# A change to a kernel

A Trainium2 kernel in raw Bass. Each change is traced through the code before it is run; then its result is given, and at the end why.

## The inputs

From the reference program:

~~~python
kernel_name = 'mk_seq_preln_d1_jaxref_r8_221f88'
~~~

The reference program's inputs, by name, type and shape:

~~~text
L0_attn_x: float32 [4, 1024, 128]
L0_attn_dn_g: float32 [128]
L0_attn_dn_b: float32 [128]
L0_attn_gates_w: float32 [128, 384]
L0_attn_gates_b: float32 [384]
L0_attn_lr_w: float32 [128, 1]
L0_attn_lr_b: float32 [1]
L0_attn_out_w: float32 [128, 128]
L0_attn_out_b: float32 [128]
L0_attn_mn_g: float32 [128]
L0_attn_mn_b: float32 [128]
L0_attn_w1: float32 [128, 128]
L0_attn_b1: float32 [128]
L0_attn_w2: float32 [128, 128]
L0_attn_b2: float32 [128]
L0_ffn_gate_w: float32 [8, 128]
L0_ffn_expert_w: float32 [8, 128, 128]
~~~

## The kernel

This version passes the check below. Parts that the changes do not touch are left out, as marked.

~~~python
from contextlib import ExitStack
import concourse.bass as bass
from concourse import mybir
P = 128
Q = 32
EPS = 1e-5
ALU = mybir.AluOpType
ACT = mybir.ActivationFunctionType
AX_X = mybir.AxisListType.X
AX_XY = mybir.AxisListType.XY
F32 = mybir.dt.float32
I32 = mybir.dt.int32
# ... lines 13 to 19 left out
):
    NS, L, C = x.shape
    E, F, _ = expert_w.shape
    T = L // P
    NB = P // Q
    TN = T * NS
    NG = 2
    TG = T // NG
    GN = TG * NS
    VW = C + 1
# ... lines 30 to 34 left out
    ALL, LOW, HIGH = (0, 1, 2, 3), (0, 1), (2, 3)
# ... lines 36 to 40 left out
    with ExitStack() as ctx:
        def sb(name, shape, dtype=F32):
            return ctx.enter_context(nc.sbuf_tensor(name, shape, dtype))
        def sem(name):
            return ctx.enter_context(nc.semaphore(name))
        ps = ctx.enter_context(nc.psum_tensor("ps", [P, 8, 512], F32))
        def tiles(bank):
            return ps[:, bank, :].rearrange("p (n c) -> p n c", n=NS)
        def rows(t):
            return t.rearrange("p n c -> p (n c)")
        ident = sb("ident", [P, P])
        cent = sb("cent", [P, P])
        epsc, onec = sb("epsc", [P, 1]), sb("onec", [P, 1])
        oner = sb("oner", [1, P])
# ... lines 55 to 61 stand in the diff
        cols = sb("cols", [P, 8])
        dng, dnb, mng, mnb, b1c, bkc, dgb, kb = [cols[:, j:j + 1] for j in range(8)]
        gw = sb("gw", [E, C])
        gwT = sb("gwT", [P, E])
        ew = sb("ew", [P, E, C])
        ewT, ewC = sb("ewT", [P, E, F]), sb("ewC", [P, E * F + E])
        COLS = (slice(0, 2 * F), slice(2 * F, 5 * F + E), slice(5 * F + E, 8 * F + E))
        x_all = sb("x_all", [P, T, NS, C])
        h_all = sb("h_all", [P, T, NS, C])
        xnT_all = sb("xnT_all", [P, T, NS, P])
        kT_all = sb("kT_all", [P, T, NS, P])
        k_all = sb("k_all", [P, T, NS, C])
        v_all = sb("v_all", [P, T, NS, VW])
        gg_all = sb("gg_all", [P, T, NS, P])
        tt_all = sb("tt_all", [P, T, NS, P])
# ... lines 77 to 91 left out
        dT_all = [sb(f"dT_all{g}", [P, GN, Q]) for g in range(NG)]
# ... lines 93 to 96 left out
        sm = sb("sm", [P, NS, C])
        xh = h_all
        mm, mw, gn = gg_all[:, 0], gg_all[:, 1], gg_all[:, 2]
# ... lines 100 to 103 left out
        sel = [kT_all[:, 2], kT_all[:, 3]]
        mx = [sb(f"mx{s}", [P, NS]) for s in range(2)]
        mask = [sb(f"mask{s}", [P, NS, E], I32) for s in range(2)]
        x_loaded = [sem(f"x_loaded{t}") for t in range(T)]
        x_half = sem("x_half")
        g_loaded, k_loaded, v_loaded, w_loaded, e_loaded = (sem("g_loaded"), sem("k_loaded"), sem("v_loaded"),
                                                            sem("w_loaded"), sem("e_loaded"))
# ... lines 111 to 117 stand in the diff
        rr_done, nb_done = sem("rr_done"), sem("nb_done")
        xh_pool, xh_act, xh_dve, xT_mm, xnT_ready = (sem("xh_pool"), sem("xh_act"), sem("xh_dve"), sem("xT_mm"),
                                                     sem("xnT_ready"))
        kT_mm, kT_ready, v_mm, v_ready = sem("kT_mm"), sem("kT_ready"), sem("v_mm"), sem("v_ready")
        k_mm, k_ready, g_mm, g_ready = sem("k_mm"), sem("k_ready"), sem("g_mm"), sem("g_ready")
# ... lines 123 to 127 left out
        prep_mm, prep_ready = sem("prep_mm"), sem("prep_ready")
        tt_act, tt_dve = sem("tt_act"), sem("tt_dve")
# ... lines 130 to 132 left out
        yb_ready, zb_ready, t12_ready = [[sem(f"{name}_ready{g}") for g in range(2)] for name in ("yb", "zb", "t12")]
        ks_mm, rv_ready, w_mm, w_ready, lrw_ready = (sem("ks_mm"), sem("rv_ready"), sem("w_mm"), sem("w_ready"),
                                                     sem("lrw_ready"))
        s_mm, s_ready, m_mm = sem("s_mm"), sem("s_ready"), sem("m_mm")
        h_dve, h_pool, xb2_ready = sem("h_dve"), sem("h_pool"), sem("xb2_ready")
        lrw_last, mm_ready, mw_mm, gn_mm = sem("lrw_last"), sem("mm_ready"), sem("mw_mm"), sem("gn_mm")
        mw_ready, gn_ready = [[sem(f"{name}_ready{pair}") for pair in range(2)] for name in ("mw", "gn")]
# ... lines 140 to 147 left out
        ex_mm, picked, default_set, scaled, added, last_added, stored = (
            sem("ex_mm"), sem("picked"), sem("default_set"), sem("scaled"), sem("added"), sem("last_added"), sem("stored"))
# ... lines 150 to 162 left out
        def earlier(eng, semaphore, value):
            if value > 0:
                eng.wait_ge(semaphore, value)
        def joined(eng, pair, t):
            if t > TG:
                eng.wait_ge(pair[1], t - TG)
            elif t > 0:
                eng.wait_ge(pair[0], t)
        def diagonal(t):
            return t[:, :, :].rearrange("p a b -> p (a b)")[:, 0:Q * Q:Q + 1]
        def span(of):
            return slice(of[0], of[-1] + 1)
        def upto(t, of):
            return NS * t + of[-1] + 1
        def by_block(t, g, r, b, lo=0, hi=TG):
            return t[r, TG * g + lo:TG * g + hi, :, Q * b:Q * b + Q].rearrange("p t n c -> p (t n) c")
# ... lines 179 to 181 left out
        def _(sp):
            sp.dma_start(x_all[:, 0, 0:2], x_v[:, 0, 0:2]).then_inc(x_loaded[0], 16)
            sp.dma_start(x_all[:, 0, 2:4], x_v[:, 0, 2:4]).then_inc(x_half, 16)
            for t in range(1, T):
                sp.dma_start(x_all[:, t], x_v[:, t]).then_inc(x_loaded[t], 16)
            for dst, src in ((wall[:, 0:C], gates_w[:, 0:C]), (wall[:, 2 * C:3 * C], gates_w[:, 2 * C:3 * C]),
                             (wall[:, 3 * C:3 * C + 1], lr_w), (ball[:, 0:3 * C], gates_b.unsqueeze(0)),
                             (ball[:, 3 * C:3 * C + 1], lr_b.unsqueeze(0))):
# ... lines 190 to 196 stand in the diff
            for t in range(T):
                if t == TG - 1:
                    continue
                sp.wait_ge(g_ready, t + 1)
                for b in LOW if t == TG - 2 else range(NB):
                    r = slice(Q * b, Q * b + Q)
                    sp.dma_start(gd[t // TG][r, t % TG * NS:t % TG * NS + NS, :],
                                 gg_all[r, t, :, Q * b:Q * b + Q]).then_inc(gd_sent[t // TG], 16)
            sp.wait_ge(tt_clear, 2)
            for g in range(NG):
                sp.wait_ge(dT_done, g + 1)
                def turned(b):
                    r = slice(Q * b, Q * b + Q)
                    return by_block(tt_all, g, r, b, 1), dT_all[g][r, NS:GN]
                def plain(b):
                    r = slice(Q * b, Q * b + Q)
                    return by_block(da_all, g, r, b, 1), d_all[g][r, NS:GN]
                for (dst, src), sent in ((turned(1), odd_sent), (turned(3), odd_sent), (plain(0), even_sent),
                                         (turned(2), even_sent), (plain(1), rest_sent), (turned(0), rest_sent)):
                    sp.dma_start(dst, src).then_inc(sent[g], 16)
# ... lines 217 to 224 stand in the diff
        @block.gpsimd
        def _(pool):
            nc.gpsimd.memset(ident[:], 0.0).then_inc(zeroed, 1)
# ... lines 228 to 241 left out
            last.then_inc(tt_clear, 1)
            for t in range(1, T):
                pool.wait_ge(rr_done, PART[t] + 1)
                for n in XH_POOL[t]:
                    nc.gpsimd.tensor_scalar(xh[:, t, n], x_all[:, t, n], mv[:, 0, t, n, 0:1], rr[:, t, 1, n:n + 1],
                                            ALU.subtract, ALU.mult).then_inc(xh_pool, 1)
            pool.wait_ge(g_loaded, 16 * 2)
            pool.wait_ge(v_loaded, 16 * 5)
            nc.gpsimd.tensor_scalar(bmean[:], dnb.broadcast_to([P, P]), 1.0 / C, None, ALU.mult).then_inc(scaled_w, 1)
            for of in (slice(0, C), slice(2 * C, 3 * C + 1)):
# ... lines 252 to 257 stand in the diff
                    last = nc.gpsimd.tensor_scalar(h_all[:, t, n], x_all[:, t, n], mv[:, 0, t, n, 0:1], rr[:, t, 0, n:n + 1],
                                                   ALU.subtract, ALU.mult)
                last.then_inc(h_pool, 1)
            def xb2_(t):
                pool.wait_ge(h_pool, t + 1)
                pool.wait_ge(h_dve, t + 1)
                nc.gpsimd.tensor_tensor(x_all[:, t], x_all[:, t], b2s[:, :].unsqueeze(1).broadcast_to([P, NS, C]),
                                        ALU.add).then_inc(xb2_ready, 1)
            def xb_(t, of=ALL):
                pool.wait_ge(h2_ready, upto(t, of))
                pool.wait_ge(xb2_ready, t + 1)
                nc.gpsimd.tensor_tensor(x_all[:, t, span(of)], x_all[:, t, span(of)], h_all[:, t, span(of)],
# ... lines 270 to 276 stand in the diff
            xb_(0, HIGH)
            xb_(1)
            for t in range(T):
                if TG <= t + 2 < T:
                    xb2_(t + 2)
                if t + 2 < T:
# ... lines 283 to 288 stand in the diff
            for dst, src in ((dng, dn_g.unsqueeze(1)), (dnb, dn_b.unsqueeze(1))):
                act.dma_start(dst, src).then_inc(g_loaded, 16)
            act.dma_start(bkc, gates_b[C:2 * C].unsqueeze(1)).then_inc(k_loaded, 16)
# ... lines 292 to 295 left out
            def xh_(t):
                act.wait_ge(nb_done, PART[t] + 1)
                for n in XH_ACT[t]:
                    nc.scalar.activation(xh[:, t, n], x_all[:, t, n], ACT.Identity, bias=nb[:, t, 1, n:n + 1],
                                         scale=rr[:, t, 1, n:n + 1]).then_inc(xh_act, 1)
            def xnT_(t):
                act.wait_ge(xT_mm, t + 1)
                nc.scalar.activation(rows(xnT_all[:, t]), ps[:, 0, :], ACT.Identity, bias=onec[:, 0:1]).then_inc(xnT_ready, 1)
            def kT_(t):
                act.wait_ge(kT_mm, t + 1)
                nc.scalar.activation(rows(kT_all[:, t]), ps[:, 1, :], ACT.Identity, bias=kb).then_inc(kT_ready, 1)
            def k_(t):
                act.wait_ge(k_mm, t + 1)
                nc.scalar.copy(rows(k_all[:, t]), ps[:, 4 + t // TG, :]).then_inc(k_ready, 1)
            def gg_(t):
                act.wait_ge(g_mm, t + 1)
                if t in (TG - 2, TG - 1):
                    for b in (3,) if t == TG - 2 else (2, 3):
                        r = slice(Q * b, Q * b + Q)
                        last = nc.scalar.copy(gd[0][r, t * NS:t * NS + NS, :], tiles(2 + t % 2)[r, :, Q * b:Q * b + Q])
                    last.then_inc(gd_act, 1)
                if t == TG - 1:
                    act.wait_ge(gd_copied, 1)
                nc.scalar.copy(rows(gg_all[:, t]), ps[:, 2 + t % 2, :]).then_inc(g_ready, 1)
# ... lines 320 to 326 stand in the diff
            root(0)
            xh_(0)
# ... lines 329 to 354 left out
            def prep(j):
# ... lines 356 to 363 left out
                elif j == 4:
                    nc.scalar.copy(ewC[:, 0:2 * F], ps[:, PREP_BANK[j], 0:2 * F])
                    last = nc.scalar.copy(ewC[:, 2 * F + E:4 * F + E], ps[:, PREP_BANK[j], 2 * F:4 * F])
                else:
                    last = nc.scalar.copy(ewC[:, 4 * F + E:8 * F + E], ps[:, PREP_BANK[j], :])
                last.then_inc(prep_ready, 1)
# ... lines 370 to 381 stand in the diff
            def yb(t):
                act.wait_ge(yb_mm, t + 1)
                nc.scalar.copy(yT[t % 2][2 * Q:3 * Q].rearrange("p n c -> p (n c)"),
                               ps[2 * Q:3 * Q, 7, 0:NS * Q]).then_inc(yb_ready[0], 1)
# ... lines 386 to 395 left out
            def y64_(t):
                act.wait_ge(y64_mm, t + 1)
                nc.scalar.copy(rows(y64[t % 2][:, :, :]), ps[0:2 * Q, 7, 0:2 * NS * Q]).then_inc(y64_ready, 1)
            def t12(t):
                act.wait_ge(t12_mm, t + 1)
                nc.scalar.mul(tt_all[0:2 * Q, t, :, 2 * Q:4 * Q],
                              ps[0:2 * Q, 7, 2 * NS * Q:4 * NS * Q].rearrange("p (n c) -> p n c", n=NS),
                              -1.0).then_inc(t12_ready[0], 1)
            def rv0(n):
                act.wait_ge(nk_done, 1)
                act.wait_ge(v_ready, 1)
                nc.scalar.mul(rv[:, n], v_all[:, 0, n, 0:C], nk[0][:, n:n + 1]).then_inc(rv_ready, 1)
            act.wait_ge(wv_mm, 1)
            nc.scalar.copy(wvc[:], ps[:, 6, 0:VW]).then_inc(wv_ready, 1)
# ... lines 410 to 416 left out
            v_(2)
            prep(2)
            k_(5)
            v_(3)
            prep(3)
# ... lines 422 to 436 stand in the diff
            t12(0)
            zb(1)
            def w_(t, n):
                act.wait_ge(w_mm, t * NS + n + 1)
                nc.scalar.copy(ww[t % 2][:, n, 0:C], ps[:, n, C:2 * C]).then_inc(w_ready, 1)
# ... lines 442 to 486 stand in the diff
                nc.scalar.mul(ww[t % 2][:, n, C:2 * C], ps[:, n, C:2 * C], v_all[:, t, n, C:VW]).then_inc(lrw_ready, 1)
            for pair, of in enumerate((LOW, HIGH)):
                act.wait_ge(m_mm, pair + 1)
                nc.scalar.copy(mm[:, span(of)], ps[:, 4 + pair, :].rearrange("p (n c) -> p n c", n=2)[:, :, C:2 * C]
# ... lines 491 to 498 stand in the diff
                                     bias=epsc[:, 0:1]).then_inc(hsd_done, len(of))
            def xroot(t):
                act.wait_ge(xmv_done, t + 1)
                nc.scalar.activation(sd2[:, 1, t], mv[:, 2, t, :, 1], ACT.Sqrt, bias=epsc[:, 0:1]).then_inc(xsd_done, 1)
            def tn_(t, of):
                act.wait_ge(hnb_done, upto(t, of))
                earlier(act, tT_mm, NS * (t - 1))
                for n in of:
                    nc.scalar.activation(tn[t % 2][:, n], h_all[:, t, n], ACT.Identity, bias=nb2[:, t, n:n + 1],
                                         scale=rr2[:, 0, t, n:n + 1]).then_inc(tn_ready, 1)
            def tT_(t, of=ALL, bank=1):
                act.wait_ge(tT_mm, upto(t, of))
                earlier(act, hid_mm, NS * (t - 1))
                nc.scalar.activation(rows(tT[t % 2][:, span(of)]), rows(tiles(bank)[:, span(of)]), ACT.Identity, bias=mnb,
                                     scale=mng).then_inc(tT_ready, len(of))
            def hid_(t, of=ALL, bank=2):
                act.wait_ge(hid_mm, upto(t, of))
                earlier(act, out_mm, NS * (t - 1))
                nc.scalar.activation(rows(hid[t % 2][:, span(of)]), rows(tiles(bank)[:, span(of)]), ACT.Relu,
                                     bias=b1c).then_inc(hid_ready, len(of))
            def x1T_(t, of=ALL, bank=1):
                act.wait_ge(x1T_mm, upto(t, of))
                nc.scalar.copy(rows(x1T[t % 2][:, span(of)]), rows(tiles(bank)[:, span(of)])).then_inc(x1T_ready, len(of))
            def default(t, pair):
                i = 2 * t + pair
# ... lines 524 to 533 stand in the diff
            tn_(0, LOW)
            hroot(0, HIGH)
            prep(4)
            tT_(0, LOW)
            tn_(0, HIGH)
            hid_(0, LOW)
            tT_(0, HIGH, 6)
            hroot(1)
            prep(5)
            hid_(0, HIGH, 7)
            tn_(1, LOW)
            x1T_(0, LOW)
# ... lines 546 to 555 stand in the diff
                if t + 1 < T:
                    hid_(t + 1)
                if t + 2 < T:
# ... lines 559 to 568 stand in the diff
            for t in range(5):
                last = nc.vector.memset(tt_all[:, t], 0.0)
            last.then_inc(tt_clear, 1)
            dve.wait_ge(ident_ready, 1)
            nc.vector.tensor_reduce(pm[:], ident[:, :].rearrange("p (b q t) -> p q b t", b=NB, q=2), AX_XY,
                                    ALU.add).then_inc(pm_ready, 1)
            def stats(j):
# ... lines 576 to 590 left out
                nc.vector.tensor_scalar(ab[:, lo:hi, 1], mv[:, 0, lo:hi, :, 1], 1.0 + EPS, EPS * EPS, ALU.mult,
                                        ALU.add).then_inc(ab_done, 1)
# ... lines 593 to 601 left out
            def xh_(t):
                dve.wait_ge(rr_done, PART[t] + 1)
                for n in XH_DVE[t]:
                    nc.vector.tensor_scalar(xh[:, t, n], x_all[:, t, n], mv[:, 0, t, n, 0:1], rr[:, t, 1, n:n + 1],
                                            ALU.subtract, ALU.mult).then_inc(xh_dve, 1)
# ... lines 607 to 616 left out
            nc.vector.tensor_tensor(kb, ps[:, 5, 0:1], bkc, ALU.add).then_inc(kb_ready, 1)
# ... lines 618 to 632 left out
            def prepare(g):
                if g == 0:
                    dve.wait_ge(gd_sent[0], 16 * (NB * (TG - 2) + len(LOW)))
# ... lines 636 to 646 left out
                for lo, hi in ((0, 12), (12, Q - 1)):
                    nc.vector.tensor_tensor(lts[:, lo:hi, lo + 1:Q], lt[:, lo:hi, lo + 1:Q],
                                            rd[:, lo + 1:Q].unsqueeze(1).broadcast_to([P, hi - lo, Q - 1 - lo]),
                                            ALU.mult).then_inc(elim, 1)
# ... lines 651 to 653 left out
                for q in range(2):
                    nc.vector.tensor_scalar(flat[:, KW * q:KW * q + (KW - 1) * (2 * KW + 1) + 1:2 * KW + 1], rd[:, q:Q:2],
                                            pm[:, q:q + 1], None, ALU.mult).then_inc(elim, 1)
            def eliminate(g, start, stop):
                done = ELIM * g + 4 + sum(2 * len(parts(j)) for j in range(start))
                sub_at = [done, done]
                for j in range(start, stop):
                    w, halves = j // 2 + 1, parts(j)
                    mul_at, mul = [0, 0], {}
                    for half, lo, hi in halves:
                        mul[half] = prod[:, half, 0:(hi - lo) * w].rearrange("p (i k) -> p i k", k=w)
                        dve.wait_ge(elim, sub_at[half])
                        nc.vector.tensor_tensor(mul[half], lts[:, j, lo:hi].unsqueeze(2).broadcast_to([P, hi - lo, w]),
                                                xi[g][:, j, 0:w].unsqueeze(1).broadcast_to([P, hi - lo, w]),
                                                ALU.mult).then_inc(elim, 1)
                        done += 1
                        mul_at[half] = done
                    for half, lo, hi in halves:
                        dve.wait_ge(elim, mul_at[half])
                        nc.vector.tensor_tensor(xi[g][:, lo:hi, 0:w], xi[g][:, lo:hi, 0:w], mul[half],
                                                ALU.subtract).then_inc(elim, 1)
                        done += 1
                        sub_at[half] = done
                    sub_at[1] = max(sub_at)
# ... lines 678 to 685 left out
            def place(g):
                dve.wait_ge(tt_clear, 2)
# ... lines 688 to 691 left out
                nc.vector.tensor_copy(by_block(da_all, g, slice(Q, 2 * Q), 1, 0, 1), d_all[g][Q:2 * Q, 0:NS]).then_inc(tt_dve, 1)
# ... lines 693 to 695 left out
            def yb(t):
                dve.wait_ge(yb_mm, t + 1)
                nc.vector.tensor_copy(yT[t % 2][2 * Q:3 * Q].rearrange("p n c -> p (n c)"),
                                      ps[2 * Q:3 * Q, 7, 0:NS * Q]).then_inc(yb_ready[1], 1)
            def zb(t):
                dve.wait_ge(zb_mm, t + 1)
                nc.vector.tensor_scalar(tt_all[2 * Q:3 * Q, t, :, 3 * Q:4 * Q],
                                        ps[2 * Q:3 * Q, 7, NS * Q:2 * NS * Q].rearrange("p (n c) -> p n c", n=NS), -1.0, None,
                                        ALU.mult).then_inc(zb_ready[1], 1)
            def t12(t):
                dve.wait_ge(t12_mm, t + 1)
                nc.vector.tensor_scalar(tt_all[0:2 * Q, t, :, 2 * Q:4 * Q],
                                        ps[0:2 * Q, 7, 2 * NS * Q:4 * NS * Q].rearrange("p (n c) -> p n c", n=NS), -1.0, None,
                                        ALU.mult).then_inc(t12_ready[1], 1)
            def rv_(t, n):
                at = t % TG * NS + n
                dve.wait_ge(ks_mm, (t - 1) * NS + n + 1)
                nc.vector.scalar_tensor_tensor(rv[:, n], v_all[:, t, n, 0:C], nk[t // TG][:, at:at + 1], ps[:, n, 0:C],
                                               ALU.mult, ALU.subtract).then_inc(rv_ready, 1)
# ... lines 715 to 719 left out
            def rv_all(t):
                for n in range(NS):
                    rv_(t, n)
            prepare(0)
            eliminate(0, 0, 14)
            norms(0)
            eliminate(0, 14, Q - 1)
            plain_(0)
# ... lines 728 to 738 stand in the diff
            turned(1)
            rv_all(3)
            place(1)
            yb(TG)
# ... lines 743 to 757 stand in the diff
                nc.vector.tensor_scalar(ww[t % 2][:, n, C:2 * C], ps[:, n, C:2 * C], v_all[:, t, n, C:VW], None,
# ... lines 759 to 766 stand in the diff
                dve.wait_ge(h_dve, t + 1)
                nc.vector.tensor_tensor(h_all[:, t, span(of)], tiles(bank)[:, span(of)], h_all[:, t, span(of)],
                                        ALU.add).then_inc(h2_ready, len(of))
            def hstats(t, of=ALL):
# ... lines 771 to 779 left out
            def hscale(t, of=ALL):
                dve.wait_ge(hsd_done, upto(t, of))
                nc.vector.reciprocal(rr2[:, 0, t, span(of)], sd2[:, 0, t, span(of)]).then_inc(hrr_done, len(of))
            def hbias(t, of=ALL):
                dve.wait_ge(hrr_done, upto(t, of))
                nc.vector.scalar_tensor_tensor(nb2[:, t, span(of)], mv[:, 1, t, span(of), 0], -1.0, rr2[:, 0, t, span(of)],
                                               ALU.mult, ALU.mult).then_inc(hnb_done, len(of))
            def x1_(t, of=ALL, bank=2):
                dve.wait_ge(out_mm, upto(t, of))
                dve.wait_ge(xb_ready, upto(t, of))
                nc.vector.tensor_tensor(x_all[:, t, span(of)], tiles(bank)[:, span(of)], x_all[:, t, span(of)],
                                        ALU.add).then_inc(x1_ready, len(of))
            def xstats(t, of):
                dve.wait_ge(x1_ready, upto(t, of))
                for n in of:
                    last = nc.vector.bn_stats(st[:, 2, t, n], x_all[:, t, n])
                last.then_inc(xst_done, len(of))
            def xaggr(t):
                dve.wait_ge(xst_done, NS * (t + 1))
                for n in range(NS):
                    last = nc.vector.bn_aggr(mv[:, 2, t, n], st[:, 2, t, n])
                last.then_inc(xmv_done, 1)
            def xscale(t):
                dve.wait_ge(xsd_done, t + 1)
                nc.vector.reciprocal(rr2[:, 1, t], sd2[:, 1, t]).then_inc(xrr_done, 1)
# ... lines 805 to 813 left out
            def pick(t, pair, j):
# ... lines 815 to 819 left out
                else:
                    dve.wait_ge(picked, (E - 1) * i + j)
                if e == 5:
                    dve.wait_ge(ex_mm, 3 * i + 3)
                nc.vector.copy_predicated(
                    sel[t % 2][:, n], mask[t % 2][:, n, E - 1 - e].unsqueeze(2).broadcast_to([P, 2, F]),
                    expert(e)).then_inc(picked, 1)
# ... lines 827 to 835 left out
            hscale(0, HIGH)
            hbias(0, HIGH)
            hstats(1)
            haggr(1)
            x1_(0, LOW)
            hscale(1)
# ... lines 842 to 847 stand in the diff
                nxt, ahead, far = t + 1 < T, t + 2 < T, t + 3 < T
                if ahead:
                    hscale(t + 2)
                choose(t, 0)
# ... lines 852 to 865 stand in the diff
                    x1_(t + 1)
# ... lines 867 to 875 stand in the diff
                pick(t, 1, 6)
                if far:
                    hstats(t + 3)
# ... lines 879 to 890 stand in the diff
                for n in of:
                    last = nc.tensor.transpose(tiles(bank)[:, n], src(n), ident[:])
                last.then_inc(ready, by)
            def four(bank, lhsT, rhs, ready, of=ALL, by=1):
                for n in of:
                    last = nc.tensor.matmul(tiles(bank)[:, n], lhsT(n), rhs(n), start=True, stop=True)
                last.then_inc(ready, by)
# ... lines 898 to 902 left out
            def kT_(t):
                pe.wait_ge(xnT_ready, t + 1)
                earlier(pe, kT_ready, t)
                nc.tensor.matmul(ps[:, 1, :], gall[:, C:2 * C], rows(xnT_all[:, t]), start=True, stop=True).then_inc(kT_mm, 1)
            def k_(t):
                pe.wait_ge(kT_ready, t + 1)
                earlier(pe, k_ready, t)
                turn(4 + t // TG, lambda n: kT_all[:, t, n], k_mm)
            def gram(t):
# ... lines 912 to 923 stand in the diff
                nc.tensor.matmul(dst, oner[:], ball[:, of], start=False, stop=True).then_inc(ready, 1)
            def prep(j):
                if j == 0:
                    pe.wait_ge(k_ready, TG)
                    pe.wait_ge(e_loaded, 32)
                    dst = ps[:, 4, 0:C]
# ... lines 930 to 932 left out
                    nc.tensor.transpose(ps[:, 4, C:C + E], gw[:], ident[0:E, 0:E]).then_inc(prep_mm, 1)
                    return
                pe.wait_ge(prep_ready, j)
                if j < 3:
                    turn(4, lambda n: ew[:, E - 1 - (EH * (j - 1) + n)], prep_mm)
                else:
                    nc.tensor.matmul(ps[:, 4, 0:E], cent[:], gwT[:], start=True, stop=True).then_inc(prep_mm, 1)
# ... lines 940 to 945 left out
            def ya(t):
                if t % TG == 0:
                    pe.wait_ge(tt_dve, t // TG + 1)
                else:
                    pe.wait_ge(odd_sent[t // TG], 16 * 2)
                earlier(pe, za_ready, t)
                joined(pe, zb_ready, t)
                for n in range(NS):
                    for bank, lo, ready in ((6, 0, ya_mm), (7, 2 * Q, yb_mm)):
                        hi = lo + Q
                        last = nc.tensor.matmul(ps[lo:lo + Q, bank, n * Q:n * Q + Q], gg_all[hi:hi + Q, t, n, lo:lo + Q],
                                                tt_all[hi:hi + Q, t, n, hi:hi + Q], start=True, stop=True)
                        if n == NS - 1:
                            last.then_inc(ready, 1)
            def za(t):
                s = t % 2
                if t % TG == 0:
                    pe.wait_ge(tt_act, 3 * (t // TG) + 1)
# ... lines 964 to 979 left out
            def y64_(t):
                joined(pe, zb_ready, t + 1)
                joined(pe, t12_ready, t)
                if t % TG == 0:
                    pe.wait_ge(tt_act, 3 * (t // TG) + 2)
                for n in range(NS):
                    last = nc.tensor.matmul(ps[0:2 * Q, 7, 2 * n * Q:2 * (n + 1) * Q], gg_all[2 * Q:4 * Q, t, n, 0:2 * Q],
                                            tt_all[2 * Q:4 * Q, t, n, 2 * Q:4 * Q], start=True, stop=True)
                last.then_inc(y64_mm, 1)
            def t12(t):
                pe.wait_ge(y64_ready, t + 1)
                pe.wait_ge(za_ready, t + 1)
                pe.wait_ge(da_clear, 1)
                if t % TG == 0:
                    pe.wait_ge(tt_act, 3 * (t // TG) + 3)
                else:
                    pe.wait_ge(rest_sent[t // TG], 16 * 2)
                for n in range(NS):
                    last = nc.tensor.matmul(ps[0:2 * Q, 7, 2 * (NS + n) * Q:2 * (NS + n + 1) * Q], da_all[:, t, n],
                                            y64[t % 2][:, n], start=True, stop=True)
                last.then_inc(t12_mm, 1)
# ... lines 1001 to 1025 left out
            v_(2)
            prep(2)
            k_(5)
            v_(3)
            prep(3)
            k_(6)
# ... lines 1032 to 1047 stand in the diff
                if n == 0:
                    joined(pe, t12_ready, t + 1)
                nc.tensor.matmul(ps[:, n, C:2 * C], tt_all[:, t, n], rv[:, n], start=True, stop=True).then_inc(w_mm, 1)
            def s_(t, n, of=slice(0, 2 * C)):
                if of.stop == C:
                    pe.wait_ge(w_ready, t * NS + n + 1)
                elif t == T - 1 and n in HIGH:
                    pe.wait_ge(lrw_last, n - 1)
                else:
# ... lines 1057 to 1068 stand in the diff
                w_(0, n)
# ... lines 1070 to 1113 stand in the diff
            def tT_(t, of=ALL, bank=1):
                pe.wait_ge(tn_ready, upto(t, of))
                earlier(pe, x1T_ready, NS * t)
                turn(bank, lambda n: tn[t % 2][:, n], tT_mm, of, len(of))
            def hid_(t, of=ALL, bank=2):
                pe.wait_ge(tT_ready, upto(t, of))
                earlier(pe, x1_ready, NS * t)
                nc.tensor.matmul(rows(tiles(bank)[:, span(of)]), w1s[:], rows(tT[t % 2][:, span(of)]), start=True,
                                 stop=True).then_inc(hid_mm, len(of))
# ... lines 1123 to 1129 left out
            def experts(t, pair, third):
                i = 2 * t + pair
                pe.wait_ge(x1T_ready, NS * t + 2 * pair + 2)
# ... lines 1133 to 1135 left out
                for n in range(2):
                    dst = ps[:, 3, n * w:n * w + w] if third == 0 else ps[:, 2 + 2 * third + n, 0:w]
                    last = nc.tensor.matmul(dst, x1T[t % 2][:, 2 * pair + n], ewC[:, of], start=True, stop=True)
                last.then_inc(ex_mm, 1)
            pe.wait_ge(gn_ready[0], 1)
            delta(0, LOW)
            pe.wait_ge(gn_ready[1], 1)
# ... lines 1143 to 1156 left out
            x1T_(0, HIGH, 6)
            pe.wait_ge(prep_ready, 6)
            experts(0, 0, 0)
            for t in range(T):
                if t + 1 < T:
# ... lines 1162 to 1170 stand in the diff
                if t + 1 < T:
                    out_(t + 1)
                experts(t, 1, 0)
# ... lines 1174 to 1194 left out
~~~

## The check

Each version is built for the chip and then run in the instruction-level simulator with its race detector on. The run must end, and the outputs must be finite and agree with the reference within bounds. A version can fail by a data race, a semaphore race, a deadlock, NaN or inf, wrong values, a read of memory that it has not written, or a refusal by the build. The simulator fills memory that was never written with NaN and refuses most reads of bytes that still belong to an earlier tile.

## Change 1, to the kernel above

~~~diff
--- before.py
+++ after.py
@@ -55,7 +55,7 @@
         pm = sb("pm", [P, 2])
         wall, gall = sb("wall", [P, 3 * C + 1]), sb("gall", [P, 3 * C + 1])
         ball = sb("ball", [1, 3 * C + 1])
-        bor = sb("bor", [1, C])
+        bob = sb("bob", [P, C])
         bmean = sb("bmean", [P, P])
         wvc, wqT = sb("wvc", [P, VW]), sb("wqT", [P, C])
         wo, w1s, w2s, b2s = sb("wo", [P, C]), sb("w1s", [P, C]), sb("w2s", [P, C]), sb("b2s", [P, C])
@@ -111,7 +111,7 @@
         zeroed, ident_ready, cent_ready, consts_ready, xi_ready, da_clear, pm_ready, row_ready = (
             sem("zeroed"), sem("ident_ready"), sem("cent_ready"), sem("consts_ready"), sem("xi_ready"),
             sem("da_clear"), sem("pm_ready"), sem("row_ready"))
-        tt_clear = sem("tt_clear")
+        tt_clear, bo_ready = sem("tt_clear"), sem("bo_ready")
         scaled_k, scaled_w, dgb_ready, kb_mm, kb_ready, wv_mm, wv_ready = (
             sem("scaled_k"), sem("scaled_w"), sem("dgb_ready"), sem("kb_mm"), sem("kb_ready"), sem("wv_mm"), sem("wv_ready"))
         stats_done, mv_done, ab_done, sd_done = sem("stats_done"), sem("mv_done"), sem("ab_done"), sem("sd_done")
@@ -190,7 +190,7 @@
                 sp.dma_start(dst, src).then_inc(v_loaded, 16)
             sp.dma_start(gw[:, :], gate_w).then_inc(e_loaded, 16)
             sp.dma_start(ew[:, :, :], expert_w.rearrange("e f h -> f e h")).then_inc(e_loaded, 16)
-            for dst, src in ((wo[:, :], out_w), (w1s[:, :], w1), (w2s[:, :], w2), (bor[:, :], out_b.unsqueeze(0)),
+            for dst, src in ((wo[:, :], out_w), (w1s[:, :], w1), (w2s[:, :], w2), (bob[:, :], out_b.partition_broadcast(P)),
                              (b2s[:, :], b2.partition_broadcast(P)), (mng, mn_g.unsqueeze(1)), (mnb, mn_b.unsqueeze(1)),
                              (b1c, b1.unsqueeze(1))):
                 sp.dma_start(dst, src).then_inc(w_loaded, 16)
@@ -217,8 +217,8 @@
             for t in range(T - 1):
                 sp.wait_ge(added, t + 1)
                 sp.dma_start(out_v[:, t], x_all[:, t]).then_inc(stored, 16)
-            for half in range(2):
-                sp.wait_ge(last_added, half + 1)
+            for half, ready, value in ((0, added, T), (1, last_added, 1)):
+                sp.wait_ge(ready, value)
                 n = slice(2 * half, 2 * half + 2)
                 sp.dma_start(out_v[:, T - 1, n], x_all[:, T - 1, n]).then_inc(stored, 16)
             sp.wait_ge(stored, 16 * (T + 1))
@@ -252,6 +252,7 @@
                 nc.gpsimd.tensor_scalar(gall[:, of], wall[:, of], dng, None, ALU.mult).then_inc(scaled_w, 1)
             pool.wait_ge(tt_dve, NG)
             pool.wait_ge(w_loaded, 16 * 8)
+            nc.gpsimd.tensor_scalar(bob[:], bob[:], 1.0 / C, None, ALU.mult).then_inc(bo_ready, 1)
             pool.wait_ge(xT_mm, T)
             for t in range(T):
                 for n in LOW:
@@ -270,7 +271,8 @@
                                         ALU.add).then_inc(xb_ready, len(of))
             def add_(t):
                 pool.wait_ge(scaled, t + 1)
-                nc.gpsimd.tensor_tensor(x_all[:, t], x_all[:, t], sel[t % 2], ALU.add).then_inc(added, 1)
+                n = span(LOW if t == T - 1 else ALL)
+                nc.gpsimd.tensor_tensor(x_all[:, t, n], x_all[:, t, n], sel[t % 2][:, n], ALU.add).then_inc(added, 1)
             for t in range(TG):
                 xb2_(t)
             xb_(0, LOW)
@@ -283,6 +285,7 @@
                     xb_(t + 2)
                 if t > 0:
                     add_(t - 1)
+            add_(T - 1)
         @block.scalar
         def _(act):
             act.dma_start(wall[:, C:2 * C], gates_w[:, C:2 * C]).then_inc(k_loaded, 16)
@@ -320,7 +323,11 @@
             def v_(t):
                 b = 2 * (t % 2)
                 act.wait_ge(v_mm, t + 1)
-                nc.scalar.copy(v_all[:, t].rearrange("p (b n) c -> p b (n c)", b=2), ps[:, b:b + 2, 0:2 * VW]).then_inc(v_ready, 1)
+                if t == T - 1:
+                    nc.scalar.copy(v_all[:, t], ps[:, 0:NS, 2 * C:2 * C + VW]).then_inc(v_ready, 1)
+                else:
+                    nc.scalar.copy(v_all[:, t].rearrange("p (b n) c -> p b (n c)", b=2),
+                                   ps[:, b:b + 2, 0:2 * VW]).then_inc(v_ready, 1)
             def nkl_(g):
                 act.wait_ge(lt_done, g + 1)
                 nc.scalar.activation(nkl[g][:], diagonal(lt), ACT.Sqrt).then_inc(nkl_done, 1)
@@ -370,12 +377,11 @@
             def plain_place(g):
                 act.wait_ge(d_done, g + 1)
                 nc.scalar.copy(by_block(da_all, g, slice(0, Q), 0, 0, 1), d_all[g][0:Q, 0:NS]).then_inc(tt_act, 1)
-            def turned_place(g):
+            def turned_place(g, b):
                 act.wait_ge(dT_done, g + 1)
                 act.wait_ge(tt_clear, 2)
-                for b in (2, 0):
-                    r = slice(Q * b, Q * b + Q)
-                    nc.scalar.copy(by_block(tt_all, g, r, b, 0, 1), dT_all[g][r, 0:NS]).then_inc(tt_act, 1)
+                r = slice(Q * b, Q * b + Q)
+                nc.scalar.copy(by_block(tt_all, g, r, b, 0, 1), dT_all[g][r, 0:NS]).then_inc(tt_act, 1)
             def ya(t):
                 act.wait_ge(ya_mm, t + 1)
                 nc.scalar.copy(yT[t % 2][0:Q].rearrange("p n c -> p (n c)"), ps[0:Q, 6, 0:NS * Q]).then_inc(ya_ready, 1)
@@ -422,15 +428,15 @@
             k_(6)
             v_(4)
             k_(7)
-            v_(5)
-            v_(6)
             plain_place(0)
             ya(0)
             yb(0)
-            turned_place(0)
+            v_(5)
+            turned_place(0, 2)
             zb(0)
             za(0)
-            v_(7)
+            turned_place(0, 0)
+            v_(6)
             y64_(0)
             ya(1)
             yb(1)
@@ -442,45 +448,65 @@
             def lrw(t, n):
                 act.wait_ge(w_ready, t * NS + n + 1)
                 nc.scalar.mul(ww[t % 2][:, n, C:2 * C], ww[t % 2][:, n, 0:C], v_all[:, t, n, C:VW]).then_inc(lrw_ready, 1)
-            def w_lrw(t):
-                w_(t, 0)
-                for n in range(1, NS):
-                    w_(t, n)
-                    lrw(t, n - 1)
-                lrw(t, NS - 1)
-            def s_(t):
-                act.wait_ge(s_mm, t + 1)
-                nc.scalar.copy(sm[:, :, :].rearrange("p (b n) c -> p b n c", b=2),
-                               ps[:, 4:6, :].rearrange("p b (n c) -> p b n c", n=2)[:, :, :, 0:C]).then_inc(s_ready, 1)
+            def s_(t, pair):
+                act.wait_ge(s_mm, 2 * t + pair + 1)
+                nc.scalar.copy(sm[:, 2 * pair:2 * pair + 2],
+                               ps[:, 4 + pair, :].rearrange("p (n c) -> p n c", n=2)[:, :, 0:C]).then_inc(s_ready, 1)
             for n in range(NS):
                 w_(0, n)
             za(1)
-            s_(0)
             y64_(1)
+            s_(0, 0)
+            s_(0, 1)
+            t12(1)
             for n in range(NS):
                 lrw(0, n)
-            t12(1)
+            ya(2)
+            yb(2)
             nkl_(1)
+            v_(T - 1)
             for t in range(1, TG - 1):
-                ya(t + 1)
-                yb(t + 1)
-                w_lrw(t)
+                w_(t, 0)
+                w_(t, 1)
+                lrw(t, 0)
+                w_(t, 2)
+                lrw(t, 1)
+                w_(t, 3)
+                lrw(t, 2)
                 zb(t + 1)
+                lrw(t, 3)
                 za(t + 1)
-                s_(t)
+                s_(t, 0)
                 y64_(t + 1)
+                s_(t, 1)
                 t12(t + 1)
+                if t + 2 < TG:
+                    ya(t + 2)
+                    yb(t + 2)
             plain_place(1)
+            turned_place(1, 2)
+            turned_place(1, 0)
             for t in range(TG - 1, T - 1):
                 if t >= TG:
                     ya(t + 1)
-                w_lrw(t)
+                w_(t, 0)
+                w_(t, 1)
+                lrw(t, 0)
+                w_(t, 2)
+                lrw(t, 1)
                 if t == TG - 1:
                     ya(t + 1)
-                    turned_place(1)
+                w_(t, 3)
+                lrw(t, 2)
+                lrw(t, 3)
                 za(t + 1)
-                s_(t)
-                y64_(t + 1)
+                s_(t, 0)
+                if t == TG - 1:
+                    s_(t, 1)
+                    y64_(t + 1)
+                else:
+                    y64_(t + 1)
+                    s_(t, 1)
             t = T - 1
             for n in LOW:
                 act.wait_ge(w_mm, t * NS + n + 1)
@@ -491,8 +517,6 @@
                                ).then_inc(mm_ready, 1)
             act.wait_ge(mw_mm, 1)
             nc.scalar.copy(mw[:, 0:2], tiles(6)[:, 0:2]).then_inc(mw_ready[0], 1)
-            act.wait_ge(gn_mm, 1)
-            nc.scalar.copy(gn[:, 0:2], tiles(7)[:, 0:2]).then_inc(gn_ready[0], 1)
             def hroot(t, of=ALL):
                 act.wait_ge(hmv_done, upto(t, of))
                 nc.scalar.activation(sd2[:, 0, t, span(of)], mv[:, 1, t, span(of), 1], ACT.Sqrt,
@@ -524,10 +548,10 @@
                 act.wait_ge(ex_mm, 3 * i + 1)
                 earlier(act, added, t - 1)
                 nc.scalar.copy(sel[t % 2][:, 2 * pair:2 * pair + 2], expert(0)).then_inc(default_set, 1)
-            def scale(t):
-                act.wait_ge(picked, 2 * (E - 1) * (t + 1))
+            def scale(t, of=ALL):
+                act.wait_ge(picked, (E - 1) * (2 * t + of[-1] // 2 + 1))
                 act.wait_ge(xrr_done, t + 1)
-                for n in range(NS):
+                for n in of:
                     last = nc.scalar.mul(sel[t % 2][:, n], sel[t % 2][:, n], rr2[:, 1, t, n:n + 1])
                 last.then_inc(scaled, 1)
             hroot(0, LOW)
@@ -546,10 +570,12 @@
             tn_(1, HIGH)
             x1T_(0, HIGH, 6)
             tT_(1)
-            hroot(2)
             for t in range(T):
                 if 0 < t < T - 1:
                     tT_(t + 1)
+                xroot(t)
+                if t == 0:
+                    hroot(2)
                 default(t, 0)
                 if 0 < t < T - 2:
                     hroot(t + 2)
@@ -559,10 +585,10 @@
                     tn_(t + 2, ALL)
                 if t > 0:
                     scale(t - 1)
-                xroot(t)
                 default(t, 1)
                 if t + 1 < T:
                     x1T_(t + 1)
+            scale(T - 1, LOW)
         @block.vector
         def _(dve):
             nc.vector.memset(oner[:], 1.0 / C).then_inc(row_ready, 1)
@@ -728,11 +754,11 @@
             turned(0)
             place(0)
             prepare(1)
-            eliminate(1, 0, 9)
+            eliminate(1, 0, 10)
             dve.wait_ge(nk_done, 1)
-            dve.wait_ge(v_ready, T)
+            dve.wait_ge(v_ready, T - 1)
             rv_all(1)
-            eliminate(1, 9, 22)
+            eliminate(1, 10, 22)
             rv_all(2)
             eliminate(1, 22, Q - 1)
             plain_(1)
@@ -743,15 +769,20 @@
             norms(1)
             zb(TG)
             dve.wait_ge(nk_done, NG)
+            dve.wait_ge(v_ready, T)
             dve.wait_ge(xT_mm, T)
+            rv_all(TG)
+            t12(TG)
             for t in range(TG, T):
-                rv_all(t)
-                t12(t)
+                if t > TG:
+                    rv_all(t)
                 if t + 1 < T:
                     yb(t + 1)
                     zb(t + 1)
                 h_(2 * (t - TG))
                 h_(2 * (t - TG) + 1)
+                if t + 1 < T:
+                    t12(t + 1)
             t = T - 1
             for n in HIGH:
                 dve.wait_ge(w_mm, t * NS + n + 1)
@@ -759,8 +790,11 @@
                                         ALU.mult).then_inc(lrw_last, 1)
             dve.wait_ge(mw_mm, 2)
             nc.vector.tensor_copy(mw[:, 2:4], tiles(1)[:, 2:4]).then_inc(mw_ready[1], 1)
-            dve.wait_ge(gn_mm, 2)
-            nc.vector.tensor_copy(gn[:, 2:4], tiles(3)[:, 2:4]).then_inc(gn_ready[1], 1)
+            dve.wait_ge(bo_ready, 1)
+            for pair, (bank, of) in enumerate(((7, LOW), (3, HIGH))):
+                dve.wait_ge(gn_mm, pair + 1)
+                nc.vector.tensor_tensor(gn[:, span(of)], tiles(bank)[:, span(of)],
+                                        bob[:, :].unsqueeze(1).broadcast_to([P, 2, C]), ALU.add).then_inc(gn_ready[pair], 1)
             def h2_(t, of=ALL, bank=0):
                 dve.wait_ge(dl_mm, upto(t, of))
                 dve.wait_ge(h_pool, t + 1)
@@ -842,6 +876,9 @@
             hbias(1)
             x1_(0, HIGH, 7)
             h2_(2)
+            xstats(0, LOW)
+            xstats(0, HIGH)
+            xaggr(0)
             hstats(2)
             haggr(2)
             for t in range(T):
@@ -852,14 +889,12 @@
                 if ahead:
                     hbias(t + 2)
                 pick(t, 0, 0)
-                xstats(t, LOW)
                 pick(t, 0, 1)
-                xstats(t, HIGH)
                 pick(t, 0, 2)
                 if far:
                     h2_(t + 3)
+                xscale(t)
                 pick(t, 0, 3)
-                xaggr(t)
                 pick(t, 0, 4)
                 pick(t, 0, 5)
                 if nxt:
@@ -867,9 +902,14 @@
                 pick(t, 0, 6)
                 choose(t, 1)
                 pick(t, 1, 0)
+                if nxt:
+                    xstats(t + 1, LOW)
                 pick(t, 1, 1)
+                if nxt:
+                    xstats(t + 1, HIGH)
                 pick(t, 1, 2)
-                xscale(t)
+                if nxt:
+                    xaggr(t + 1)
                 pick(t, 1, 3)
                 pick(t, 1, 4)
                 pick(t, 1, 5)
@@ -879,12 +919,11 @@
                     haggr(t + 3)
             t = T - 1
             dve.wait_ge(xrr_done, T)
-            for n in range(NS):
-                dve.wait_ge(picked, (E - 1) * (2 * t + n // 2 + 1))
+            dve.wait_ge(picked, 2 * (E - 1) * T)
+            for n in HIGH:
                 last = nc.vector.scalar_tensor_tensor(x_all[:, t, n], sel[t % 2][:, n], rr2[:, 1, t, n:n + 1], x_all[:, t, n],
                                                       ALU.mult, ALU.add)
-                if n % 2 == 1:
-                    last.then_inc(last_added, 1)
+            last.then_inc(last_added, 1)
         @block.tensor
         def _(pe):
             def turn(bank, src, ready, of=ALL, by=1):
@@ -912,12 +951,14 @@
                 pe.wait_ge(kT_ready, t + 1)
                 earlier(pe, g_ready, t - 1)
                 four(2 + t % 2, lambda n: kT_all[:, t, n], lambda n: kT_all[:, t, n], g_mm)
-            def v_(t):
+            def v_(t, of=ALL):
                 earlier(pe, v_ready, t - 1)
-                for n in range(NS):
-                    last = nc.tensor.matmul(ps[:, 2 * (t % 2) + n // 2, VW * (n % 2):VW * (n % 2) + VW], xnT_all[:, t, n], wvc[:],
-                                            start=True, stop=True)
-                last.then_inc(v_mm, 1)
+                for n in of:
+                    dst = (ps[:, n, 2 * C:2 * C + VW] if t == T - 1 else
+                           ps[:, 2 * (t % 2) + n // 2, VW * (n % 2):VW * (n % 2) + VW])
+                    last = nc.tensor.matmul(dst, xnT_all[:, t, n], wvc[:], start=True, stop=True)
+                if NS - 1 in of:
+                    last.then_inc(v_mm, 1)
             def folded(dst, of, ready):
                 nc.tensor.matmul(dst, cent[:], gall[:, of], start=True, stop=False)
                 nc.tensor.matmul(dst, bmean[:], wall[:, of], start=False, stop=False)
@@ -1032,16 +1073,18 @@
             v_(4)
             k_(7)
             v_(5)
-            v_(6)
             ya(0)
-            v_(7)
+            v_(6, LOW)
             za(0)
+            v_(6, HIGH)
             y64_(0)
             ya(1)
+            v_(7, LOW)
             t12(0)
             za(1)
+            v_(7, HIGH)
             def ks(t, n):
-                pe.wait_ge(s_ready, t)
+                pe.wait_ge(s_ready, 2 * (t - 1) + n // 2 + 1)
                 nc.tensor.matmul(ps[:, n, 0:C], kT_all[:, t, n], sm[:, n], start=True, stop=True).then_inc(ks_mm, 1)
             def w_(t, n):
                 pe.wait_ge(rv_ready, t * NS + n + 1)
@@ -1057,12 +1100,12 @@
                     pe.wait_ge(lrw_ready, t * NS + n + 1)
                 last = nc.tensor.matmul(both(n)[:, of], k_all[:, t, n], ww[t % 2][:, n, of],
                                         start=t == 0 and n % 2 == 0 and of.start == 0, stop=True, skip_group_check=True)
-                if of.start == 0 and n == NS - 1:
+                if of.start == 0 and n % 2 == 1:
                     last.then_inc(s_mm, 1)
                 elif t == T - 1 and n % 2 == 1:
                     last.then_inc(m_mm, 1)
             FIRST, SECOND = slice(0, C), slice(C, 2 * C)
-            pe.wait_ge(v_ready, T)
+            pe.wait_ge(v_ready, T - 1)
             pe.wait_ge(k_ready, T)
             pe.wait_ge(prep_ready, 4)
             for n in range(NS):
@@ -1070,44 +1113,46 @@
             y64_(1)
             for n in range(NS):
                 s_(0, n, FIRST)
+            t12(1)
             for t in range(1, T):
                 for n in range(NS):
                     ks(t, n)
                 if t == TG:
-                    y64_(t)
-                    ya(t + 1)
-                t12(t)
-                if t + 1 < T and t + 1 not in (TG, TG + 1):
+                    t12(t)
+                if t + 1 < T and t + 1 != TG:
                     ya(t + 1)
                 for n in range(NS):
                     w_(t, n)
                 if t == 1:
                     for n in range(NS):
                         s_(0, n, SECOND)
+                if t + 1 == T:
+                    continue
                 if t + 1 == TG:
                     ya(t + 1)
-                    for n in range(NS):
-                        s_(t, n)
+                else:
                     za(t + 1)
-                elif t + 1 < T:
+                for n in LOW:
+                    s_(t, n)
+                if t + 1 == TG:
                     za(t + 1)
-                    for n in range(NS):
-                        s_(t, n)
+                else:
                     y64_(t + 1)
+                for n in HIGH:
+                    s_(t, n)
+                if t + 1 == TG:
+                    y64_(t + 1)
+                else:
+                    t12(t + 1)
             for n in range(NS):
                 s_(T - 1, n, SECOND)
             pe.wait_ge(w_loaded, 16 * 8)
-            for bank, of in ((7, LOW), (3, HIGH)):
-                nc.tensor.matmul(rows(tiles(bank)[:, span(of)]), oner[:], bor[:, :].unsqueeze(1).broadcast_to([1, 2, C]),
-                                 start=True, stop=True)
             for pair, of in enumerate((LOW, HIGH)):
                 pe.wait_ge(mm_ready, pair + 1)
                 four((6, 1)[pair], lambda n: mm[:, n], lambda n: wqT[:], mw_mm, of)
             for pair, (bank, of) in enumerate(((7, LOW), (3, HIGH))):
                 pe.wait_ge(mw_ready[pair], 1)
-                for n in of:
-                    last = nc.tensor.matmul(tiles(bank)[:, n], mw[:, n], wo[:], start=False, stop=True, skip_group_check=True)
-                last.then_inc(gn_mm, 1)
+                four(bank, lambda n: mw[:, n], lambda n: wo[:], gn_mm, of)
             def delta(t, of=ALL, bank=0):
                 earlier(pe, h2_ready, NS * t if t > 1 else 2 * t)
                 four(bank, lambda n: xnT_all[:, t, n], lambda n: gn[:, n], dl_mm, of, len(of))
@@ -1162,9 +1207,11 @@
                     tT_(t + 1)
                 if t > 0:
                     experts(t, 0, 0)
-                if t + 1 < T:
+                if 0 < t < T - 1:
                     hid_(t + 1)
                 experts(t, 0, 1)
+                if t == 0:
+                    hid_(t + 1)
                 if t + 3 < T:
                     delta(t + 3)
                 experts(t, 0, 2)
~~~

### Trace

1. Hunks in order.
- `bor` [1,C] becomes `bob` [P,C]; semaphore `bo_ready` is added.
- SP: loads `bob` by partition broadcast; the last store waits on `added` T and `last_added` 1.
- Pool: scales `bob`; `add_` for t = T-1 covers LOW only, and a final `add_(T-1)` is appended.
- ACT: `v_(T-1)` reads banks 0..3 at columns 2C:2C+VW; `turned_place` is split by block; `v_(5)`, `v_(6)` and `v_(7)` move; `s_` is split by bank pair; the t loops are reordered; the `gn` copies go; `scale` takes `of`; `xroot` moves.
- DVE: `v_ready` waits become T-1, then T; `t12` moves; `gn` is formed with the `bob` add; `xstats`, `xaggr` and `xscale` move.
- PE: `v_` takes `of` and a new destination for t = 7; `ks` and `s_` count by pair; the y/z chain is reordered; the bias matmul is removed.

2. Sizes. `x_all[:, 0, 0:2]` and `[2:4]` give NS = 4. `tiles` splits 512 columns by NS = 4 into tiles of C, so C = 128 and VW = 129. ACT used `v_(7)` last and the final copy names T-1; `k_(7)` likewise gives T = 8, TG = 4.

3. `bob`. The loop holds eight `w_loaded` DMAs as before, and Pool waits `w_loaded` 128 before scaling by 1/C. Is the 1/C still right? The old bias was `oner` (value 1/C) times `bor`, one row, hence out_b/C. The same value results. DVE waits `bo_ready` 1, then reads one PSUM tile and one SBUF tile, which is a legal pair. `bob` grows by 512 bytes per partition, which is small.

4. `gn`. Both products now use `four` with start=True per tile; each is one matmul with no accumulation, so clearing the bank's bits harms nothing. `gn_mm` reaches 1 for bank 7 and 2 for bank 3, and DVE waits those in turn. PE waits `gn_ready[0]` and `gn_ready[1]`, both now from DVE. Closed.

5. `v_` placement. For t < 7 tile n goes to bank `2 * (t % 2) + n // 2`, columns `VW * (n % 2)` onward. For t = 6: n=0 is bank 0, columns 0..128; n=1 is bank 0, columns 129..257; n=2 and n=3 are the same in bank 1. For t = 7: tile n is bank n, columns 256..384. Does t = 7 meet t = 6? Tile (7,0) writes bank 0 columns 256..384, and (6,1) occupies 129..257. Columns 256 and 257 are shared; bank 1 shares them between (7,1) and (6,3). These hold value channel 127 and the lr column.

6. Is the ACT read of t = 6 finished before PE writes t = 7? PE order is `v_(5)`, `ya(0)`, `v_(6, LOW)`, `za(0)`, `v_(6, HIGH)`, `y64_(0)`, `ya(1)`, `v_(7, LOW)`. The guard in `v_` is `earlier(pe, v_ready, t - 1)`, so t = 7 waits `v_ready` 6. ACT increments in order v_(0)..v_(6), so 6 covers only v_(0) to v_(5). The old placement put t = 7 in banks 2 and 3, last used by t = 5, and the value 6 was right there. Now banks 0 and 1 need 7.

7. Could another wait imply it? ACT order: `plain_place(0)`, `ya(0)`, `yb(0)`, `v_(5)`, `turned_place(0, 2)`, `zb(0)`, `za(0)`, `turned_place(0, 0)`, `v_(6)`, `y64_(0)`, `ya(1)`.
- PE `y64_(0)` waits `joined(pe, zb_ready, 1)`, which is ACT `zb(0)`, and `tt_act` 2. `plain_place` gives 1, `turned_place(0, 2)` gives 2. Both precede `v_(6)`.
- PE `ya(1)` waits `odd_sent[0]` 32 (SP DMAs, after `dT_done`), `za_ready` 1 (ACT `za(0)`, before `v_(6)`) and `zb_ready` 1.
- The unseen part of `za(0)` cannot wait on ACT `v_(6)`: that copy waits `v_mm` 7, which `v_(6, HIGH)` gives only after `za(0)`.
- The first PE wait implying ACT `v_(6)` is `t12(0)` on `y64_ready` 1, and it stands after `v_(7, LOW)`.
So PE writes columns 256..384 of banks 0 and 1 with nothing ordering them after ACT's `ps[:, 0:2, 0:258]` copy. The bytes overlap, and even the disjoint columns share bank and quadrants, which the Trainium skill's PSUM page calls a collision between TensorE and ScalarE.

8. `v_(7, HIGH)`: banks 2 and 3, last read by `v_(5)`, so `v_ready` 6 suffices.

9. ACT `v_(T - 1)` reads banks 0..3 after ACT `yb(2)`, hence after PE `ks(1, *)`. DVE `rv_all(1)` waits `v_ready` T-1 = 7 and reads banks 0..3; PE `w_(1, n)` then writes bank n after `rv_ready` and `t12_ready` 2. ACT `t12(1)` precedes `v_(7)`, so neither wait covers that copy. Byte ranges are disjoint here (256..384 against 0..255), but this is a second unordered same-bank pair.

10. Progress. PE `y64_(4)` comes after `s_(3, HIGH)`; ACT does `s_(3,0)`, `s_(3,1)`, `y64_(4)`: consistent. PE at t = 4 runs `ks`, then `t12(4)`, `ya(5)`, `w_(4,0)` with DVE `t12_ready` 1; DVE runs `rv_all(4)`, `t12(4)`, `yb(5)`: it moves on. `s_mm` reaches 2 per step, as `2 * t + pair + 1` demands; `ks` waits `2 * (t - 1) + n // 2 + 1`, correct. No cycle appears.

11. Tail. `added` reaches 8 after `add_(7)`; SP waits T = 8 for the LOW half, and DVE handles HIGH through `last_added` 1. `scale(7, LOW)` waits `picked` 7*(14+1) = 105, correct.

12. Ranking. The step 7 overlap is unordered on every schedule, and a race detector would meet it early, ahead of step 9. Lost lr values would be a consequence only if timing went badly. A data race is forecast.

Verdict before the run: it fails with a data race (chance of passing: 5 in 100).

### Result

The version failed with a data race.

~~~text
PsumBankConflict: PSUM bank conflict (core 0): PE WRITE(ps) and the earlier Activation READ(ps) both use PSUM bank 0, partitions 0-31, and nothing orders them: the earlier instruction is Activation instruction #77 and engine PE is only synchronized with Activation instructions through #75.
Prior Instruction I-434 : ACT TensorCopy wait:S[v_mm]>=7 out=[dt.float32@v_all_set+3096:[[4128, 128], [1, 516]]] in=[dt.float32@ps_set:[[4096, 128], [512, 2], [1, 258]]]  update:S[v_ready]++1
Current Instruction I-2594 :  PE Matmult wait:S[v_ready]>=6 out=[dt.float32@ps_set+256:[[4096, 128], [1, 129]]] in=[dt.float32@wvc_set:[[129, 128], [1, 129]], dt.float32@xnT_all_set+3584:[[4096, 128], [1, 128]]] start_tensor_calc=True stop_tensor_calc=True tile_size=(128, 128) tile_position=(0, 0) 
~~~

## Trying a fix

Step 7 found it: ACT #77 is the `v_(6)` copy (`v_mm` 7), the PE matmul is tile (7,0), and its `v_ready` 6 misses that copy. A repair needs 7 there; step 9's late `v_(T - 1)` copy must also precede `s_(0, 0)`, which gates `ks`.

~~~diff
--- before.py
+++ after.py
@@ -457,4 +457,5 @@
             za(1)
             y64_(1)
+            v_(T - 1)
             s_(0, 0)
             s_(0, 1)
@@ -465,5 +466,4 @@
             yb(2)
             nkl_(1)
-            v_(T - 1)
             for t in range(1, TG - 1):
                 w_(t, 0)
@@ -953,5 +953,5 @@
                 four(2 + t % 2, lambda n: kT_all[:, t, n], lambda n: kT_all[:, t, n], g_mm)
             def v_(t, of=ALL):
-                earlier(pe, v_ready, t - 1)
+                earlier(pe, v_ready, t if t == T - 1 else t - 1)
                 for n in of:
                     dst = (ps[:, n, 2 * C:2 * C + VW] if t == T - 1 else
~~~

`v_ready` 7 covers ACT's read of banks 0 and 1, and `v_(6)` needs nothing from PE after `ya(1)`, so no cycle arises. The moved copy follows every `w_(0, n)` and precedes the `s_ready` counts that gate `ks(1, n)`, so `rv_all(1)` and `w_(1, n)` come after it. `v_mm` 8 is already due by then. The risk left is a further unordered pair in the reordered chain or in left-out lines; passing is more likely than not. Chance of passing: 80 in 100.

The patched version passed the check.

The pass confirms that the two edits together leave no fault that the check finds; it was not run on a chip. The patch cures the fault: PE now waits for the copy. It gives up the overlap of `v_(7, LOW)` with ACT's `v_(6)` read, and the late place of `v_(T - 1)`. "A repair needs 7 there" is too strong: placing `v_(7, LOW)` after `t12(0)` would also order it. "must also precede" is too strong: with the copy left in its place, a PE wait on `v_ready` T before `w_(1, n)` and a DVE wait on it before `rv_all(1)` would order the copy too. That such a version would not deadlock rests on left-out lines, which raise the `lt_done` that ACT `nkl_(1)` waits for before the copy. No run tested either alternative, or either edit alone.

## Why change 1 failed

The deciding rule is on the Trainium skill's PSUM page: two engines that access one bank and quadrant must be ordered, whichever columns they touch. If the two meet on a chip, it raises `PSUM_COLLISION` and the read can return wrong data. Before the change the banks of t = 7 had `v_(5)` as last reader, so `t - 1` sufficed. `pe.wait_ge(v_ready, T)` before `w_(0, n)` then kept the `v_(7)` copy clear of later use.

The trace in hindsight. Steps 6 and 7 decided it, and they hold: the wait leaves out `v_(6)`, and the first wait that implies it comes too late. The synchronized point in the message agrees, since `za(0)` and `turned_place(0, 0)` stand just before `v_(6)`. One remark in step 3 is false, without bearing on the verdict: `bob` does not grow the allocation by 512 bytes per partition, because `bor` [1, C] already reserved its 512 bytes on all 128 partitions.

Step 7 touched left-out lines of `za(0)` but argued round them from `v_mm` 7. The second pair, in step 9, follows from the printed waits, but the first run stopped before reaching it, so no message confirms it.

To carry over. When a change moves one iteration's PSUM destination to other banks, recount the reuse wait against the last access by any other engine to the new banks, in the quadrants written; a value such as t - 1 that fitted two alternating bank pairs can be one short.
